# A change to a kernel

A Trainium2 kernel in raw Bass. Each change is traced through the code before it is run; then its result is given, and at the end why.

## The inputs

From the reference program:

~~~python
kernel_name = 'mk_gnn_resnorm_d4_gnn_r32_1f9c45'
~~~

The reference program's inputs, by name, type and shape:

~~~text
x: float32 [3125, 32]
src: int32 [53125]
dst: int32 [53125]
edge_attr_10: float32 [53125, 10]
edge_attr_3: float32 [53125, 3]
edge_attr_32: float32 [53125, 32]
edge_weight: float32 [53125]
L0_gnn_W1a: float32 [32, 128]
L0_gnn_b1a: float32 [128]
L0_gnn_W2a: float32 [128, 32]
L0_gnn_b2a: float32 [32]
L0_gnn_W1b: float32 [32, 128]
L0_gnn_b1b: float32 [128]
L0_gnn_W2b: float32 [128, 32]
L0_gnn_b2b: float32 [32]
L1_gnn_W1: float32 [10, 16]
L1_gnn_W2: float32 [16, 896]
L3_gnn_W_gat: float32 [32, 256]
L3_gnn_att_src: float32 [8, 32]
L3_gnn_att_dst: float32 [8, 32]
L3_gnn_bias_gat: float32 [32]
L3_gnn_w1: float32 [32, 128]
L3_gnn_b1: float32 [128]
L3_gnn_w2: float32 [128, 32]
L3_gnn_b2: float32 [32]
L3_gnn_g1: float32 [32]
L3_gnn_be1: float32 [32]
L3_gnn_g2: float32 [32]
L3_gnn_be2: float32 [32]
~~~

## The kernel

This version passes the check below. Parts that the changes do not touch are left out, as marked.

~~~python
from contextlib import ExitStack
import numpy as np
import concourse.bass as bass
from concourse import mybir
ALU = mybir.AluOpType
ACT = mybir.ActivationFunctionType
F32 = mybir.dt.float32
BF16 = mybir.dt.bfloat16
F16 = mybir.dt.float16
I32 = mybir.dt.int32
AX = mybir.AxisListType
N, E, D = 3125, 53125, 32
HID = 128
HEADS = 8
P = 128
TILES = 8
GROUP = P * TILES
# ... lines 18 to 21 left out
NB = -(-(N + 1 + P) // P)
NT = NB * P
# ... lines 24 to 26 left out
CH = 2
QUARTS, NARROW = 4, 32
assert NG % 2 == 0 and NB % CH == 0
MUL, MOUT, FEAT = 16, 8, 80
# ... lines 31 to 38 left out
        self.nc, self.ctx, self.ins = nc, ctx, ins
# ... lines 40 to 49 left out
    def sb(self, name, shape, dt=F32, ctx=None):
        return (ctx or self.ctx).enter_context(self.nc.sbuf_tensor(name, shape, dt))
    def ps(self, name, ctx, shape=(P, 512), dt=F32):
        return ctx.enter_context(self.nc.psum_tensor(name, list(shape), dt))
# ... lines 54 to 129 left out
def act_match_at(act, t, at, row, g, off, step):
    step(act.activation(off[:].rearrange("p u e -> p (u e)"), row[:], ACT.Square, bias=t.node_neg[:, bass.ds(g, 1)]))
    return act.activation(at[:].rearrange("p u e -> p e u"), off[:].rearrange("p u e -> p (u e)").rearrange(
        "p (e u) -> p e u", u=TILES), ACT.Relu, bias=1.0, scale=-1.0)
def act_match_of(act, t, of, g, off, step):
    for u in range(TILES):
        ins = act.activation(off[:, u, :], t.iota_f[:], ACT.Square,
                             bias=t.rel_neg[:, bass.ds(g, 1), u:u + 1].rearrange("p g u -> p (g u)"))
    step(ins)
    return act.activation(of[:], off[:], ACT.Relu, bias=1.0, scale=-1.0)
# ... lines 140 to 153 left out
def setup(k, t):
# ... lines 155 to 157 left out
    with ExitStack() as ctx:
# ... lines 159 to 161 left out
        loads = [
            (t.ident[:], ins["ident"]), (t.tri[:], ins["tri"]), (t.spill[:], ins["spill"]),
# ... lines 164 to 188 left out
def windows(k, t):
# ... lines 190 to 194 left out
    with ExitStack() as ctx:
# ... lines 196 to 207 left out
        part = k.sb("win_part", [P, 1], F32, ctx)
        block = ctx.enter_context(nc.Block())
        @block.sync
        def _(sp):
# ... lines 212 to 220 left out
            sp.dma_start(t.first[:], ins["first"]).then_inc(loaded, 16)
# ... lines 222 to 232 left out
        def _(dve):
# ... lines 234 to 252 left out
            step(dve, dve.tensor_copy(t.first16[:], t.first[:, 0:1]))
# ... lines 254 to 265 left out
            step(dve, dve.tensor_scalar(part[:], t.spill[:], -float(SPILL), None, ALU.add))
            step(dve, dve.tensor_scalar(t.node[:], lo, part[:, 0:1], None, ALU.add))
# ... lines 268 to 272 left out
def mlp(k, tag, xT_name, xT_ap, nets, prepare=None):
    nc = k.nc
    n = len(nets)
    loaded = k.sem(f"{tag}_loaded")
    hid_done, relu_done = k.sems(f"{tag}_hid", n), k.sems(f"{tag}_relu", n)
    out_done, add_done = k.sems(f"{tag}_out", n), k.sems(f"{tag}_add", n)
    with ExitStack() as ctx:
        w1 = [k.sb(f"{tag}_w1_{i}", [D, HID], F32, ctx) for i in range(n)]
# ... lines 281 to 290 stand in the diff
        def _(sp):
            if xT_ap is None:
                sp.dma_start(xT[:], k.ins[xT_name]).then_inc(loaded, 16)
            for i, (a, b, c, d, _) in enumerate(nets):
                sp.dma_start(w1[i][:], k.ins[a]).then_inc(loaded, 16)
                sp.dma_start(b1[i][:], k.ins[b].rearrange("(h o) -> h o", o=1)).then_inc(loaded, 16)
                sp.dma_start(w2[i][:], k.ins[c]).then_inc(loaded, 16)
                sp.dma_start(b2[i][:], k.ins[d].partition_broadcast(P)).then_inc(loaded, 16)
        @block.tensor
# ... lines 300 to 336 stand in the diff
        rest = k.sb("l0t_rest", [P, 2, NB, D], F32, ctx)
        block = ctx.enter_context(k.nc.Block())
        @block.sync
        def _(sp):
            sp.dma_start(rows_of(t.h2), h2[:]).then_inc(stored, 16)
# ... lines 342 to 347 left out
def l0_edges_general(k, t, ctx):
    nc, ins = k.nc, k.ins
    loaded, tick, sp_tick = k.sems("l0_loaded", 2), k.sem("l0_tick"), k.sem("l0_sp_tick")
    gathered, mul_done, mm_done = k.sems("l0_gathered", 4), k.sems("l0_mul", 4), k.sems("l0_mm", 4)
# ... lines 352 to 362 left out
    before = k.sb("l0_before", [P, TILES, P], F32, ctx)
# ... lines 364 to 368 left out
    ps = [k.ps(f"l0_ps{q}", ctx, (P, 2, QUAD, 2 * D)) for q in range(4)]
# ... lines 370 to 403 left out
        def add(s, q, u):
            b, c = q // 2, QUAD * (q % 2) + u
            pool.indirect_dma_start(
                out=table[s][:], out_offset=bass.IndirectOffsetOnAxis(ap=to[s][b][:, c:c + 1], axis=0),
                in_=rows[q][:, side[s], u, :], in_offset=None, compute_op=ALU.add).then_inc(added[s], 16)
# ... lines 409 to 440 left out
    def _(dve):
        for q in range(4):
            dve.sem_inc(mul_done[q], 1)
        with dve.Fori(0, NITER) as i:
            for b in range(2):
# ... lines 446 to 466 left out
                for half in range(2):
                    q, c = 2 * b + half, QUAD * half
# ... lines 469 to 474 left out
    def _(act):
# ... lines 476 to 479 left out
        with act.Fori(0, NITER) as i:
            for b in range(2):
# ... lines 482 to 485 left out
                for half in range(2):
                    q = 2 * b + half
                    act.wait_ge(mm_done[q], i + 2)
                    act.wait_ge(rows_free[q], i + 1)
                    act.copy(rows[q][:], ps[q][:]).then_inc(rows_ready[q], 1)
# ... lines 491 to 505 left out
def l0_edges_windows(k, t, ctx):
# ... lines 507 to 510 left out
    fetched, sig_done, mul_done, mm_done = k.sem("w0_fetched"), k.sem("w0_sig"), k.sem("w0_mul"), k.sem("w0_mm")
    part_done, rest_done, ranked = k.sems("w0_part", 3), k.sems("w0_rest", 2), k.sem("w0_ranked")
    hid_done, relu_done = k.sem("w0_hid"), k.sem("w0_relu")
# ... lines 514 to 521 left out
    assert BC * CHUNKS == BLOCKS
# ... lines 523 to 527 left out
    w1 = k.sb("w0_w1", [TILES * 10, TILES * MUL], F32, ctx)
# ... lines 529 to 542 left out
    p_fetch, p_src, p_dst, p_hid = (k.ps(f"w0_p_{name}", ctx) for name in ("fetch", "src", "dst", "hid"))
# ... lines 544 to 548 left out
    def _(sp):
# ... lines 550 to 562 left out
        for u in range(TILES):
            sp.dma_start(w1[u * 10:(u + 1) * 10, u * MUL:(u + 1) * MUL], ins["L1_W1"]).then_inc(wts, 16)
# ... lines 565 to 609 left out
    def _(dve):
        dve.memset(blank16[:], 0.0).then_inc(dve_step, 1)
        dve.memset(w1[:], 0.0).then_inc(dve_step, 1)
        def pick(b, c):
            for j in range(BC):
                ins_ = dve.tensor_scalar(oh[c][:, j, :], row_s[b][:], t.node_id[:, c * BC + j:c * BC + j + 1], None,
                                         ALU.is_equal)
            ins_.then_inc(oh_done, 1)
# ... lines 618 to 621 left out
        for c in range(CHUNKS):
            pick(0, c)
        match_at(0)
        with dve.Fori(0, NITER) as i:
            for b in range(2):
# ... lines 627 to 632 left out
                def ahead(c):
                    dve.wait_ge(oh_used, g * CHUNKS + (c + 1))
                    pick(1 - b, c)
# ... lines 636 to 654 left out
                step(dve.scalar_tensor_tensor(
                    out=away[:], in0=p_rank, scalar=t.first[:, 1:2],
# ... lines 657 to 661 left out
    def _(act):
        act.sem_inc(rows_free, 1)
        act.sem_inc(rows_ready, 1)
        act.sem_inc(relu_done, 1)
        def sigmoid(g, b, turn):
            act.wait_ge(loaded[b], turn * (16 * LOADS))
            act.activation(msg[b][:, :, D:2 * D], feat[b][:].rearrange("p (u d) -> p u d", d=D),
                           ACT.Sigmoid).then_inc(sig_done, 1)
        def squares(g, rows, neg):
            for u in range(TILES):
                ins_ = act.activation(off[:, u, :], rows(u), ACT.Square,
                                      bias=neg[:, bass.ds(g, 1), u:u + 1].rearrange("p g u -> p (g u)"))
            ins_.then_inc(act_step, 1)
        def match_eq(g, b):
            squares(g, lambda u: row_s[b][:, u * P:(u + 1) * P], t.src_neg)
            act.wait_ge(act_step, g * 2 + 1)
            act.activation(eq[b][:], off[:], ACT.Relu, bias=1.0, scale=-1.0).then_inc(eq_done, 1)
        def match_of(g, b):
            squares(g, lambda u: t.lanes16[:], t.rel_neg)
            act.wait_ge(act_step, g * 2 + 2)
            act.activation(of[b][:], off[:], ACT.Relu, bias=1.0, scale=-1.0).then_inc(of_done, 1)
# ... lines 683 to 686 left out
        with act.Fori(0, NITER) as i:
            for b in range(2):
# ... lines 689 to 691 left out
                act.copy(parts[b][:, 0], msg[b][:]).then_inc(part_done[0], 1)
                act.wait_ge(hid_done, g + 1)
                act.activation(t.hid[:, bass.ds(g * TILES, TILES), :],
                               p_hid[:, 0:TILES * MUL].rearrange("p (u c) -> p u c", c=MUL), ACT.Relu,
                               scale=HID_SCALE).then_inc(relu_done, 1)
                act.wait_ge(rest_done[0], g + 1)
                act.copy(parts[b][:, 1], rest[0][:]).then_inc(part_done[1], 1)
# ... lines 699 to 701 left out
                act.copy(parts[b][:, 2], rest[1][:]).then_inc(part_done[2], 1)
# ... lines 703 to 710 left out
                act.copy(rows_s[b][:], p_src[:].rearrange("p (u d) -> p u d", d=2 * D)).then_inc(rows_ready, 1)
    @block.tensor
    def _(pe):
# ... lines 714 to 738 left out
        def hidden(b, nth):
            pe.wait_ge(relu_done, nth)
            pe.matmul(p_hid[:, 0:TILES * MUL], emb[b][:], w1[:], start=True, stop=True).then_inc(hid_done, 1)
# ... lines 742 to 746 left out
        with pe.Fori(0, NITER) as i:
            for b in range(2):
# ... lines 749 to 766 left out
                pe.matmul(p_dst[:, 0:2 * D], t.ident[:], cur[b][:], start=False, stop=True).then_inc(mm_done, 1)
# ... lines 768 to 854 left out
def l1_edges_general(k, t, ctx):
# ... lines 856 to 859 left out
    turned, hid_done, turn_copied, relu_done = k.sem("l1_turned"), k.sem("l1_hid"), k.sem("l1_turn_copied"), k.sem("l1_relu")
    g_done, prod_done, sum_done = k.sem("l1_g"), k.sem("l1_prod"), k.sem("l1_sum")
    tanh_done, msg_done = k.sem("l1_tanh"), k.sem("l1_msg")
    mm_done, rows_ready, rows_free = k.sems("l1_mm", 4), k.sems("l1_rows", 4), k.sems("l1_rows_free", 4)
# ... lines 864 to 873 left out
    w1 = k.sb("l1_w1", [10, MUL], F32, ctx)
# ... lines 875 to 880 left out
    hid = [k.sb(f"l1_hid{i}", [P, QUAD, MUL], F32, ctx) for i in range(2)]
# ... lines 882 to 888 left out
    p_turn, p_hid, p_sum = (k.ps(f"l1_p{n}", ctx) for n in ("turn", "hid", "sum"))
# ... lines 890 to 896 left out
    def _(sp):
# ... lines 898 to 904 left out
        sp.dma_start(w1[:], ins["L1_W1"]).then_inc(wts, 16)
# ... lines 906 to 927 left out
        def add(q, u):
            b, c = q // 2, QUAD * (q % 2) + u
            pool.indirect_dma_start(
                out=t.l1_dst[:], out_offset=bass.IndirectOffsetOnAxis(ap=to[b][:, c:c + 1], axis=0),
                in_=rows[q][:, u, :], in_offset=None, compute_op=ALU.add).then_inc(added, 16)
# ... lines 933 to 958 left out
    def _(dve):
# ... lines 960 to 979 left out
        first = [0]
        def first_step(ins_):
            first[0] += 1
            ins_.then_inc(dve_step, 1)
            dve.wait_ge(dve_step, first[0])
        dots(0, 0, 0, 32 * QUAD, first_step)
        with dve.Fori(0, NITER) as i:
            for q in range(4):
                b, half, c = q // 2, q % 2, QUAD * (q % 2)
# ... lines 989 to 994 left out
                def multiply(u):
                    n = i * (4 * QUAD) + (q * QUAD + u)
                    dve.wait_ge(g_done, n + 1)
                    dve.tensor_tensor(prod[u][:], p_g[u % 2][:, :, 0:HALF].rearrange("p a (x c) -> p a x c", c=MUL),
                                      over(hid[q % 2][:, u, :].unsqueeze(1).unsqueeze(1), [P, 2, HALF // MUL, MUL]),
                                      ALU.mult).then_inc(prod_done, 1)
# ... lines 1001 to 1005 left out
                dve.wait_ge(relu_done, i * 4 + (q + 1))
# ... lines 1007 to 1038 left out
    def _(act):
# ... lines 1040 to 1051 left out
        def turn(nth, n):
            act.wait_ge(hid_done, n)
            act.activation(hid[nth % 2][:].rearrange("p t c -> p (t c)"), p_hid[:, 0:QUAD * MUL], ACT.Relu,
                           scale=HID_SCALE).then_inc(relu_done, 1)
            act.wait_ge(turned, n)
            act.copy(featT[nth % 2][0:FEAT], p_turn[0:FEAT, :]).then_inc(turn_copied, 1)
# ... lines 1058 to 1060 left out
        with act.Fori(0, NITER) as i:
            for q in range(4):
# ... lines 1063 to 1069 left out
                act.copy(rows[q][:], p_sum[:, 0:QUAD * D].rearrange("p (t d) -> p t d", d=D)).then_inc(rows_ready[q], 1)
    @block.tensor
    def _(pe):
# ... lines 1073 to 1075 left out
        def turn(q, nth, feat_turn):
            b, c = q // 2, q % 2
            for u in range(QUAD):
                mm = pe.matmul(p_hid[:, u * MUL:(u + 1) * MUL], emb[b][:, (c * QUAD + u) * P:(c * QUAD + u + 1) * P],
                               w1[:], start=True, stop=True)
            mm.then_inc(hid_done, 1)
            pe.wait_ge(dots_done[q], feat_turn)
            pe.wait_ge(comps_done[q], feat_turn)
            for u in range(QUAD):
                mm = pe.transpose(p_turn[0:FEAT, u * P:(u + 1) * P],
                                  feat[nth % 2][:, u].rearrange("p s f -> p (s f)"), t.ident[:])
            mm.then_inc(turned, 1)
# ... lines 1088 to 1119 left out
def l1_edges_windows(k, t, ctx):
# ... lines 1121 to 1125 left out
    turned, turn_copied, g_done, prod_done, sum_done = (
        k.sem("w1_turned"), k.sem("w1_turn_copied"), k.sem("w1_g"), k.sem("w1_prod"), k.sem("w1_sum"))
    act_step, pool_step = k.sem("w1_act"), k.sem("w1_pool")
    tanh_done, msg_done, mm_done, dve_step = k.sem("w1_tanh"), k.sem("w1_msg"), k.sem("w1_mm"), k.sem("w1_dve")
# ... lines 1130 to 1184 left out
    def _(pool):
# ... lines 1186 to 1190 left out
        def messages(i, q):
            g, c = i * 2 + q // 2, QUAD * (q % 2)
            turn = i * 4 + (q + 1)
# ... lines 1194 to 1196 left out
            pool.wait_ge(mm_done, turn)
# ... lines 1198 to 1202 left out
            pool.wait_ge(tanh_done, turn)
# ... lines 1204 to 1241 left out
    def _(dve):
# ... lines 1243 to 1264 left out
        def match_at(g, b, turn):
            dve.wait_ge(loaded[b], turn * (16 * LOADS))
            dve.tensor_scalar(at[b][:].rearrange("p u e -> p (u e)"), row[b][:], t.lane[:, 0:1], None,
                              ALU.is_equal).then_inc(at_done, 1)
        first = [0]
        def first_step(ins_):
            first[0] += 1
            ins_.then_inc(dve_step, 1)
            dve.wait_ge(dve_step, first[0])
        match_at(0, 0, 1)
        dots(0, 0, 0, 16 * QUAD, 1, first_step)
        with dve.Fori(0, NITER) as i:
            for q in range(4):
                b, half, c = q // 2, q % 2, QUAD * (q % 2)
# ... lines 1279 to 1284 left out
                def multiply(u):
                    n = i * (4 * QUAD) + (q * QUAD + u)
                    dve.wait_ge(g_done, n * 2 + 2)
                    dve.tensor_tensor(prod[u][:], p_g[u % 2][:, :, 0:HALF].rearrange("p a (x c) -> p a x c", c=MUL),
                                      over(t.hid[:, bass.ds(n, 1), :].unsqueeze(1), [P, 2, HALF // MUL, MUL]),
                                      ALU.mult).then_inc(prod_done, 1)
# ... lines 1291 to 1319 left out
    def _(act):
# ... lines 1321 to 1324 left out
        def place(q, nth):
            act.wait_ge(fetched, nth)
            act.copy(xg[q][:, :, 1, :], p_fetch[q % 2][:, 0:QUAD * D].rearrange("p (t d) -> p t d", d=D)).then_inc(placed, 1)
# ... lines 1328 to 1335 left out
        def turn(nth, n):
            act.wait_ge(turned, n)
            act.copy(featT[nth % 2][:], p_turn[:]).then_inc(turn_copied, 1)
        def match_of(g, b, half, n):
            for u in range(half * QUAD, half * QUAD + QUAD):
                ins_ = act.activation(off[:, u - half * QUAD, :], t.iota_f[:], ACT.Square,
                                      bias=t.rel_neg[:, bass.ds(g, 1), u:u + 1].rearrange("p g u -> p (g u)"))
# ... lines 1343 to 1359 left out
        with act.Fori(0, NITER) as i:
            for q in range(4):
# ... lines 1362 to 1372 left out
                if q % 2 == 1:
                    act.wait_ge(mm_done, i * 4 + (q + 3))
                    act.wait_ge(rows_free, i * 2 + (b + 1))
                    act.copy(rows[b][:], p_sum[:, b * D:(b + 1) * D]).then_inc(rows_ready, 1)
    @block.tensor
    def _(pe):
# ... lines 1379 to 1388 left out
        def turn(q, nth, feat_turn):
            pe.wait_ge(dots_done[q], feat_turn)
            pe.wait_ge(comps_done[q], feat_turn)
            for u in range(QUAD):
                mm = pe.transpose(p_turn[:, u * P:(u + 1) * P], feat[nth % 2][:, u], t.ident[:])
            mm.then_inc(turned, 1)
# ... lines 1395 to 1472 left out
def l2_edges_general(k, t, ctx):
    nc, ins = k.nc, k.ins
    loaded, tick, sp_tick = k.sems("l2_loaded", 2), k.sem("l2_tick"), k.sem("l2_sp_tick")
    gathered, mul_done, mm_done = k.sems("l2_gathered", 4), k.sems("l2_mul", 4), k.sems("l2_mm", 4)
# ... lines 1477 to 1479 left out
    W = D + 1
# ... lines 1481 to 1487 left out
    ps = [k.ps(f"l2_ps{q}", ctx) for q in range(4)]
# ... lines 1489 to 1548 left out
    def _(dve):
# ... lines 1550 to 1552 left out
        with dve.Fori(0, NITER) as i:
            for b in range(2):
# ... lines 1555 to 1561 left out
                for half in range(2):
                    q, c = 2 * b + half, QUAD * half
# ... lines 1564 to 1570 left out
    def _(act):
# ... lines 1572 to 1575 left out
        with act.Fori(0, NITER) as i:
            for q in range(4):
                act.wait_ge(mm_done[q], i + 2)
                act.wait_ge(rows_free[q], i + 1)
                act.copy(rows[q][:], ps[q][:, 0:QUAD * W].rearrange("p (u w) -> p u w", w=W)).then_inc(rows_ready[q], 1)
# ... lines 1581 to 1593 left out
def l2_edges_windows(k, t, ctx):
    nc = k.nc
    loaded, tick, sp_tick = k.sems("w2_loaded", 2), k.sem("w2_tick"), k.sem("w2_sp_tick")
    at_done, eq_done, fetched, mul_done, mm_done = (
        k.sem("w2_at"), k.sem("w2_eq"), k.sem("w2_fetched"), k.sem("w2_mul"), k.sem("w2_mm"))
# ... lines 1599 to 1604 left out
    W = D + 1
    PER_BANK = 5
    BANKS = BLOCKS // PER_BANK
    assert BANKS * PER_BANK == BLOCKS
# ... lines 1609 to 1710 left out
    def _(act):
        act.sem_inc(rows_ready, 1)
        act.sem_inc(rows_free, 1)
        with act.Fori(0, NITER) as i:
            for b in range(2):
# ... lines 1716 to 1718 left out
                act.copy(parts[b][:, :, 0, :], msg[b][:]).then_inc(part_done[0], 1)
                act.wait_ge(rest_done[0], g + 1)
                act.copy(parts[b][:, :, 1, :], rest[0][:]).then_inc(part_done[1], 1)
                act.wait_ge(rest_done[1], g + 1)
                act.copy(parts[b][:, :, 2, :], rest[1][:]).then_inc(part_done[2], 1)
                act.wait_ge(rows_free, g + 1)
                act.copy(to[b][:], t.to_src[:, bass.ds(g, 1), DENSE:TILES].rearrange("p g u -> p (g u)"))
                act.wait_ge(mm_done, g + 2)
                act.copy(rows[b][:], p_src[:, 0:TABLES * W].rearrange("p (u w) -> p u w", w=W)).then_inc(rows_ready, 1)
# ... lines 1728 to 1765 left out
def turn_nodes(k, tag, t, x, xT):
    nc = k.nc
    picked, turned, copied = k.sem(f"{tag}_picked"), k.sem(f"{tag}_turned"), k.sem(f"{tag}_copied")
    with ExitStack() as ctx:
        part = k.sb(f"{tag}_part", [P, CH, D], F32, ctx)
        ps = k.ps(f"{tag}_ps", ctx)
        block = ctx.enter_context(nc.Block())
        @block.vector
        def _(dve):
            with dve.Fori(0, NB // CH) as c:
                dve.wait_ge(turned, c + 1)
                dve.tensor_copy(part[:], x[:, bass.ds(c * CH, CH), :]).then_inc(picked, 1)
        @block.tensor
        def _(pe):
            pe.sem_inc(turned, 1)
            with pe.Fori(0, NB // CH) as c:
                pe.wait_ge(picked, c + 1)
                pe.wait_ge(copied, c + 1)
                for b in range(CH):
                    mm = pe.transpose(ps[0:D, b * P:(b + 1) * P], part[:, b, :], t.ident[:])
                mm.then_inc(turned, 1)
        @block.scalar
        def _(act):
            act.sem_inc(copied, 1)
            with act.Fori(0, NB // CH) as c:
                act.wait_ge(turned, c + 2)
                act.copy(xT[:, bass.ds(c * (CH * P), CH * P)], ps[0:D, 0:CH * P]).then_inc(copied, 1)
def l3_scores(k, t, xT, a_all):
    nc, ins = k.nc, k.ins
    picked = k.sem("l3s_picked")
    loaded, dve_step, mm_done, copied, stored, done = (
        k.sem("l3s_loaded"), k.sem("l3s_dve"), k.sem("l3s_mm"), k.sem("l3s_copied"), k.sem("l3s_stored"), k.sem("l3s_done"))
    with ExitStack() as ctx:
# ... lines 1799 to 1807 stand in the diff
            sp.dma_start(wg[:], ins["L3_W_gat"].rearrange("d (h c) -> d h c", c=D)).then_inc(loaded, 16)
            for n, name in enumerate(("att_src", "att_dst")):
                sp.dma_start(att[:, n].rearrange("d h c -> d (h c)"),
                             ins[f"L3_{name}"].rearrange("h c -> (h c)").partition_broadcast(D)).then_inc(loaded, 16)
            sp.wait_ge(done, 1)
            sp.dma_start(rows_of(t.x3), x_a[:]).then_inc(stored, 16)
            sp.wait_ge(stored, 16)
        @block.vector
        def _(dve):
            step = chained(dve_step)
# ... lines 1818 to 1848 stand in the diff
    gathered, kept, spread = k.sems("l3m_gathered", 4), k.sems("l3m_kept", 4), k.sems("l3m_spread", 4)
    read, put = k.sem("l3m_read"), k.sems("l3m_put", QUAD)
    eq_done, diag_done, mm_done, red_done, new_done = (
        k.sems("l3m_eq", 2), k.sem("l3m_diag"), k.sem("l3m_mm"), k.sem("l3m_red"), k.sem("l3m_new"))
    consts, dve_step = k.sem("l3m_consts"), k.sem("l3m_step")
    LOADS = 3
    W = D + HEADS
# ... lines 1856 to 1866 left out
    ps = [k.ps(f"l3m_ps{n}", ctx, (P, HEADS, P)) for n in range(2)]
# ... lines 1868 to 1929 left out
    def _(dve):
# ... lines 1931 to 1933 left out
        step(dve, dve.tensor_scalar(low[:], t.ident[:], LOWEST, None, ALU.mult))
# ... lines 1935 to 1937 left out
        with dve.Fori(0, NITER) as i:
            for q in range(4):
# ... lines 1940 to 1948 left out
                def spread_out(u):
                    n = i * 16 + (q * QUAD + u)
                    dve.wait_ge(mm_done, n + 1)
                    ins_ = dve.tensor_tensor(diag[u % 2][:], over(t.ident[:].unsqueeze(1), [P, HEADS, P]),
# ... lines 1953 to 1970 left out
    def _(act):
        for q in range(4):
            act.sem_inc(kept[q], 1)
        with act.Fori(0, NITER) as i:
            for q in range(4):
                act.wait_ge(gathered[q], (i + 1) * (16 * QUAD))
                act.copy(t.x_edge[:, bass.ds(i * 16 + q * QUAD, QUAD), :], xg[q][:]).then_inc(kept[q], 1)
# ... lines 1978 to 1994 left out
def l3_max_windows(k, t, ctx):
# ... lines 1996 to 1998 left out
    neq_done, turned, copied, mm_done, red_done = (
# ... lines 2000 to 2003 left out
    W = D + HEADS
    PARTS = 3
    K = PARTS * HEADS
# ... lines 2007 to 2009 left out
    low, ident = k.sb("m_low", [P, P], BF16, ctx), k.sb("m_ident", [P, P], BF16, ctx)
    pick_f, pick = k.sb("m_pick_f", [K, HEADS], F32, ctx), k.sb("m_pick", [P, HEADS, P], BF16, ctx)
# ... lines 2012 to 2014 left out
    aT = [k.sb(f"m_aT{b}", [P, GROUP], BF16, ctx) for b in range(2)]
# ... lines 2016 to 2018 left out
    ps = [k.ps(f"m_ps{n}", ctx, (P, 2, 512)) for n in range(2)]
# ... lines 2020 to 2023 left out
    def _(sp):
# ... lines 2025 to 2027 left out
        sp.dma_start(pick_f[:], ins["pick"]).then_inc(filled, 16)
# ... lines 2029 to 2075 left out
    def _(dve):
# ... lines 2077 to 2079 left out
        step(dve, dve.tensor_scalar(low[:], t.ident[:], LOWEST, None, ALU.mult))
        step(dve, dve.tensor_copy(ident[:], t.ident[:]))
        step(dve, dve.memset(pick[:], 0.0))
        step(dve, dve.tensor_copy(pick[0:K], over(pick_f[:].unsqueeze(2), [K, HEADS, P])))
        for b in range(2):
            step(dve, dve.memset(aT[b][:], 0.0))
        STEPS = 4
        def prepare(g, b, turn, count):
# ... lines 2088 to 2091 left out
            a, pt = xg[b][:, :, D:W], parts[b]
            dve.wait_ge(gathered[b], turn * (16 * TILES))
            step(dve.tensor_copy(pt[:, :, 0, :], a))
            step(dve.tensor_tensor(rest[:, 0], a, pt[:, :, 0, :], ALU.subtract))
            step(dve.tensor_copy(pt[:, :, 1, :], rest[:, 0]))
            step(dve.tensor_tensor(rest[:, 1], rest[:, 0], pt[:, :, 1, :], ALU.subtract))
            dve.tensor_copy(pt[:, :, 2, :], rest[:, 1]).then_inc(split_done[b], 1)
# ... lines 2099 to 2112 left out
    def _(act):
        def differ(g, b, turn):
            act.wait_ge(loaded[b], turn * (16 * LOADS))
            act.activation(neq[b][:].rearrange("p u e -> p e u"), row[b][:].rearrange("p (e u) -> p e u", u=TILES),
                           ACT.Square, bias=t.node_neg[:, bass.ds(g, 1)]).then_inc(neq_done, 1)
        differ(0, 0, 1)
        act.wait_ge(consts, 6)
        act.wait_ge(turned, 1)
        act.copy(aT[0][0:K], p_turn[:]).then_inc(copied, 1)
        with act.Fori(0, NITER) as i:
            for b in range(2):
                g = i * 2 + b
                act.wait_ge(gathered[b], (i + 1) * (16 * TILES))
                act.copy(t.x_edge[:, bass.ds(g * TILES, TILES), :], xg[b][:]).then_inc(kept[b], 1)
                act.wait_ge(mm_done, g * HEADS + 1)
                differ(g + 1, 1 - b, i + (b + 1))
                act.wait_ge(turned, g + 2)
                act.copy(aT[1 - b][0:K], p_turn[:]).then_inc(copied, 1)
    @block.tensor
    def _(pe):
        pe.wait_ge(consts, 6)
        pe.sem_inc(red_done, 2)
        def turn(b, nth):
            pe.wait_ge(split_done[b], nth)
            for u in range(TILES):
                mm = pe.transpose(p_turn[:, u * P:(u + 1) * P], parts[b][:, u].rearrange("p a h -> p (a h)"), ident[:])
            mm.then_inc(turned, 1)
        turn(0, 1)
        with pe.Fori(0, NITER) as i:
            for b in range(2):
                g = i * 2 + b
                pe.wait_ge(copied, g + 1)
                pe.wait_ge(neq_done, g + 1)
                for h in range(HEADS):
                    if h == 5:
                        turn(1 - b, i + (b + 1))
                    pe.wait_ge(red_done, g * HEADS + (h + 1))
                    for half in range(2):
                        pe.matmul(ps[h % 2][:, half, :], pick[:, h, :], aT[b][:, half * 512:(half + 1) * 512],
                                  start=True, stop=False)
                        mm = pe.matmul(ps[h % 2][:, half, :], low[:],
                                       neq[b][:, half * 4:half * 4 + 4, :].rearrange("p u e -> p (u e)"),
# ... lines 2155 to 2157 left out
def l3_max_narrow(k, t, ctx):
# ... lines 2159 to 2161 left out
    neq_done, turned, copied, mm_done, red_done = (
# ... lines 2163 to 2167 left out
    W = D + HEADS
    PARTS = 3
    K = PARTS * HEADS
    PASSES = 2
    HP = HEADS // PASSES
    R = QUARTS * NARROW // HP
    assert HP * NARROW == P and GROUP // QUARTS == TILES * R
    idx = [k.sb(f"n_idx{b}", [P, TILES], I32, ctx) for b in range(2)]
    row = [k.sb(f"n_row{b}", [P, GROUP], F16, ctx) for b in range(2)]
    ident = k.sb("n_ident", [P, P], BF16, ctx)
    lane_neg = k.sb("n_lane_neg", [P, 1], F32, ctx)
    pick_f = k.sb("n_pick_f", [K, HEADS], F32, ctx)
    pick = k.sb("n_pick", [P, PASSES, HP, NARROW], BF16, ctx)
# ... lines 2181 to 2189 left out
    ps = [k.ps(f"n_ps{n}", ctx, (P, QUARTS, GROUP // QUARTS)) for n in range(PASSES)]
# ... lines 2191 to 2194 left out
    def _(sp):
# ... lines 2196 to 2201 left out
        sp.dma_start(pick_f[:], ins["pick"]).then_inc(filled, 16)
        for hp in range(HP):
            sp.dma_start(fold[hp * NARROW:(hp + 1) * NARROW], ins["ident"][0:NARROW, 0:NARROW]).then_inc(filled, 16)
# ... lines 2205 to 2236 left out
    def _(dve):
# ... lines 2238 to 2259 left out
        def prepare(b, turn, step):
            a, pt = xg[b][:, :, D:W], parts[b]
            dve.wait_ge(gathered[b], turn * (16 * TILES))
# ... lines 2263 to 2266 left out
            dve.tensor_copy(pt[:, :, 2, :], rest[:, 1]).then_inc(split_done[b], 1)
# ... lines 2268 to 2295 left out
    def _(act):
        def differ(b, turn):
            act.wait_ge(loaded[b], turn * (16 * LOADS))
            act.activation(mv[b][NARROW:2 * NARROW], row[b][NARROW:2 * NARROW], ACT.Square,
                           bias=lane_neg[NARROW:2 * NARROW, 0:1]).then_inc(neq_done, 1)
        act.wait_ge(consts, 5)
        differ(0, 1)
        act.wait_ge(turned, 1)
        act.copy(mv[0][0:K], p_turn[:]).then_inc(copied, 1)
        with act.Fori(0, NITER) as i:
            for b in range(2):
                g = i * 2 + b
                act.wait_ge(gathered[b], (i + 1) * (16 * TILES))
                act.copy(t.x_edge[:, bass.ds(g * TILES, TILES), :], xg[b][:]).then_inc(kept[b], 1)
                act.wait_ge(mm_done, g * PASSES)
                differ(1 - b, i + (b + 1))
                act.wait_ge(turned, g + 2)
                act.copy(mv[1 - b][0:K], p_turn[:]).then_inc(copied, 1)
    @block.tensor
    def _(pe):
        pe.wait_ge(consts, 11)
        def turn(b, nth):
            pe.wait_ge(split_done[b], nth)
            for u in range(TILES):
                mm = pe.transpose(p_turn[:, u * P:(u + 1) * P], parts[b][:, u].rearrange("p a h -> p (a h)"), ident[:])
            mm.then_inc(turned, 1)
        turn(0, 1)
        with pe.Fori(0, NITER) as i:
            for b in range(2):
                g = i * 2 + b
                pe.wait_ge(copied, g + 1)
                pe.wait_ge(neq_done, g + 1)
                edges = mv[b][0:2 * NARROW].rearrange("k (u q r) -> k q u r", u=TILES, q=QUARTS)
                for a in range(PASSES):
                    pe.wait_ge(red_done, g * PASSES)
                    for n in range(QUARTS):
                        mm = pe.matmul(ps[a][:, n, :], pick[0:2 * NARROW, a].rearrange("k h n -> k (h n)"), edges[:, n],
                                       start=True, stop=True)
                    mm.then_inc(mm_done, 1)
                turn(1 - b, i + (b + 1))
# ... lines 2336 to 2342 left out
        for j in range(NB):
            mm = pe.transpose(p_top[:, j * HEADS:(j + 1) * HEADS], top[:, j * P:(j + 1) * P], t.ident[0:HEADS, 0:HEADS])
# ... lines 2345 to 2388 left out
def l3_edges_general(k, t, ctx):
    nc, ins = k.nc, k.ins
    loaded, tick, sp_tick = k.sems("l3_loaded", 2), k.sem("l3_tick"), k.sem("l3_sp_tick")
    gathered, used, mm_done = k.sems("l3_gathered", 4), k.sems("l3_used", 4), k.sems("l3_mm", 4)
# ... lines 2393 to 2396 left out
    W = HEADS * D + HEADS
# ... lines 2398 to 2407 left out
    ps = [k.ps(f"l3_ps{n}", ctx, (P, QUAD, 512)) for n in range(2)]
# ... lines 2409 to 2497 left out
    def _(act):
# ... lines 2499 to 2502 left out
        with act.Fori(0, NITER) as i:
            for q in range(4):
# ... lines 2505 to 2509 left out
                act.copy(rows[q][:], ps[q % 2][:, :, 0:W]).then_inc(rows_ready[q], 1)
# ... lines 2511 to 2523 left out
def l3_edges_windows(k, t, ctx):
# ... lines 2525 to 2527 left out
    al_done, exp_done, msg_done, mm_done = k.sem("w3_al"), k.sem("w3_exp"), k.sem("w3_msg"), k.sem("w3_mm")
# ... lines 2529 to 2531 left out
    W = HEADS * D + HEADS
# ... lines 2533 to 2572 left out
    def _(dve):
# ... lines 2574 to 2577 left out
        def match_at(b, turn):
            dve.wait_ge(loaded[b], turn * (16 * LOADS))
# ... lines 2580 to 2608 left out
    def _(act):
# ... lines 2610 to 2614 left out
        def sums(g, b):
            act.wait_ge(mm_done, g + 2)
            act.wait_ge(rows_free, g + 1)
            act.copy(rows[b][:], p_sum[b][:, 0:W]).then_inc(rows_ready, 1)
# ... lines 2619 to 2627 left out
    def _(pe):
        pe.sem_inc(mm_done, 1)
        def fetch(b, nth):
            pe.wait_ge(at_done, nth)
            for u in range(TILES):
                for part in range(3):
                    mm = pe.matmul(p_dm[b][:, u * 2 * HEADS:(u + 1) * 2 * HEADS], at[b][:, u, :], win[b][:, part, :],
                                   start=(part == 0), stop=(part == 2))
# ... lines 2636 to 2649 left out
def l3_attend(k, t, h, self_w):
    nc, ins = k.nc, k.ins
    loaded, dve_step, norm_done = k.sem("l3a_loaded"), k.sem("l3a_dve"), k.sem("l3a_norm")
    picked, turned, copied, mm_done, out_done = (
        k.sem("l3a_picked"), k.sem("l3a_turned"), k.sem("l3a_copied"), k.sem("l3a_mm"), k.sem("l3a_out"))
    var_ready, std_ready = k.sem("l3a_var"), k.sem("l3a_std")
    HC = HEADS * D
    with ExitStack() as ctx:
# ... lines 2658 to 2668 stand in the diff
        def _(sp):
            sp.dma_start(a[0][:], rows_of(t.l3_dst)).then_inc(loaded, 16)
            for hd in range(HEADS):
                sp.dma_start(wg[D * (hd % 4):D * (hd % 4 + 1), hd // 4, :],
                             ins["L3_W_gat"][:, hd * D:(hd + 1) * D]).then_inc(loaded, 16)
# ... lines 2674 to 2676 left out
        def _(dve):
            step = chained(dve_step)
            dve.wait_ge(loaded, 16 * LOADS)
            den = a[0][:, :, HC:HC + HEADS]
# ... lines 2681 to 2684 left out
            step(dve, dve.tensor_tensor(a[0][:, :, 0:HC], a[0][:, :, 0:HC], a[1][:, :, 0:HC], ALU.add))
            step(dve, dve.tensor_scalar(den, den, 1e-16, None, ALU.add))
            step(dve, dve.reciprocal(den, den))
            step(dve, dve.tensor_scalar(den, den, 1.0 / HEADS, None, ALU.mult))
            for hd in range(HEADS):
# ... lines 2690 to 2701 stand in the diff
            step(dve, dve.tensor_tensor(h[:], h[:], over(vecs[:, 1:2, :], [P, NB, D]), ALU.mult))
# ... lines 2703 to 2731 stand in the diff
        k.sem("fin_loaded"), k.sem("fin_dve"), k.sem("fin_var"), k.sem("fin_std"), k.sem("fin_done"), k.sem("fin_stored"))
    with ExitStack() as ctx:
        vecs = k.sb("fin_vecs", [P, 2, D], F32, ctx)
        c, q, st = (k.sb("fin_c", [P, NB, D], F32, ctx), k.sb("fin_q", [P, NB, D], F32, ctx),
                    k.sb("fin_st", [P, 4, NB], F32, ctx))
# ... lines 2737 to 2761 left out
def l3(k, t, out):
# ... lines 2763 to 2767 left out
    with ExitStack() as ctx:
        self_w = k.sb("self_w", [P, NB, HEADS], F32, outer)
        t.x_edge = k.sb("x_edge", [P, NG * TILES, D + HEADS], F32, ctx)
        with ExitStack() as c0:
            a_all = k.sb("a_all", [P, NB, 2 * HEADS], F32, c0)
            t.l3_mx = k.sb("l3_mx", [P, NB, HEADS], F32, c0)
            with ExitStack() as c1:
                xT = k.sb("l3_xT", [D, NT], F32, c1)
                turn_nodes(k, "l3t", t, t.x, xT)
                l3_scores(k, t, xT, a_all)
# ... lines 2778 to 2782 left out
    with ExitStack() as ctx:
        h, ff = k.sb("l3_h", [P, NB, D], F32, ctx), k.sb("l3_ff", [P, NB, D], F32, ctx)
        l3_attend(k, t, h, self_w)
        xT = k.sb("l3_hT", [D, NT], F32, ctx)
        turn_nodes(k, "l3u", t, h, xT)
        mlp(k, "l3f", None, xT, [("L3_w1", "L3_b1", "L3_w2", "L3_b2", ff)])
# ... lines 2789 to 2791 left out
def program(nc, ins, out, upto=99):
    with ExitStack() as ctx:
        k = Kit(nc, ctx, ins)
        t = Tables()
        t.ident, t.tri = k.sb("ident", [P, P]), k.sb("tri", [P, P])
# ... lines 2797 to 2820 left out
        t.first, t.first16 = k.sb("first", [P, 2]), k.sb("first16", [P, 1], BF16)
# ... lines 2822 to 2826 left out
        t.hid = k.sb("hid", [P, NG * TILES, MUL], F32, hid_ctx)
        with ExitStack() as c0:
            t.h1, h2 = k.sb("h1", [P, NB, D], F32, c0), k.sb("h2", [P, NB, D], F32, c0)
            mlp(k, "l0m", "xT", None, [("L0_W1a", "L0_b1a", "L0_W2a", "L0_b2a", t.h1),
# ... lines 2831 to 2866 left out
def layouts(inputs):
# ... lines 2868 to 2875 left out
    first = np.stack([2.0 ** order, 2.0 ** np.maximum(order + 1.0, -126.0)], axis=1).astype(np.float32)
# ... lines 2877 to 2880 left out
    out = {
        "src_row": rows_by_tile(padded(a("src"), el, N)), "dst_row": rows_by_tile(padded(a("dst"), el, N)),
        "x_rows": x, "xT": np.ascontiguousarray(x.T),
# ... lines 2884 to 2887 left out
        "iota": np.arange(P, dtype=np.int32), "pick": np.tile(np.eye(HEADS, dtype=np.float32), (3, 1)),
        "ident": np.eye(P, dtype=np.float32), "tri": np.tril(np.ones((P, P), np.float32), -1),
# ... lines 2890 to 2894 left out
        "first": first,
# ... lines 2896 to 2901 left out
    for name in ("W_gat", "att_src", "att_dst", "bias_gat", "w1", "b1", "w2", "b2", "g1", "be1", "g2", "be2"):
# ... lines 2903 to 2914 left out
~~~

## The check

Each version is built for the chip and then run in the instruction-level simulator with its race detector on. The run must end, and the outputs must be finite and agree with the reference within bounds. A version can fail by a data race, a semaphore race, a deadlock, NaN or inf, wrong values, a read of memory that it has not written, or a refusal by the build. The simulator fills memory that was never written with NaN and refuses most reads of bytes that still belong to an earlier tile. The race detector takes semaphore waits and drains, with what follows from them, as order. Queue order serves between TensorE's matmuls and transposes, except in the row-tile case below; on another engine it does not order a compute instruction's write after an earlier compute instruction's read, whatever the distance. It also counts as data races, when nothing orders them, two engines on one PSUM bank and 32-partition quadrant, reads included; two matmuls from different row tiles of one tiling mode into one bank and quadrant; and two Pool instructions in which different Q7 cores both read or both write the same 16 partitions, the cores being counted from each operand's start partition. A wait on an engine's compute instruction covers its earlier compute instructions. Most reads of SBUF or PSUM bytes last written under another tensor's name are refused, padding included.

## Change 1, to the kernel above

~~~diff
--- before.py
+++ after.py
@@ -281,10 +281,12 @@
         b1 = [k.sb(f"{tag}_b1_{i}", [HID, 1], F32, ctx) for i in range(n)]
         w2 = [k.sb(f"{tag}_w2_{i}", [HID, D], F32, ctx) for i in range(n)]
         b2 = [k.sb(f"{tag}_b2_{i}", [P, D], F32, ctx) for i in range(n)]
-        hid = [k.sb(f"{tag}_h{i}", [HID, CH * P], F32, ctx) for i in range(n)]
-        ph = [k.ps(f"{tag}_ph{i}", ctx) for i in range(n)]
-        po = [k.ps(f"{tag}_po{i}", ctx) for i in range(n)]
+        hid = [[k.sb(f"{tag}_h{i}_{h}", [HID, CH * P], F32, ctx) for h in range(2)] for i in range(n)]
+        ph = [[k.ps(f"{tag}_ph{i}_{h}", ctx) for h in range(2)] for i in range(n)]
+        po = [[k.ps(f"{tag}_po{i}_{h}", ctx) for h in range(2)] for i in range(n)]
         block = ctx.enter_context(nc.Block())
+        LAST = NB // CH - 1
+        assert LAST % 2 == 0
         n_loads = 4 * n + (xT_ap is None)
         xT = k.sb(f"{tag}_xT", [D, NT], F32, ctx) if xT_ap is None else xT_ap
         @block.sync
@@ -300,37 +302,57 @@
         def _(pe):
             pe.wait_ge(loaded, 16 * n_loads)
             for i in range(n):
-                pe.sem_inc(out_done[i], 1)
-            with pe.Fori(0, NB // CH) as c:
+                pe.sem_inc(out_done[i], 2)
+            def hidden(c, h, first):
                 for i in range(n):
-                    pe.matmul(ph[i][:, 0:CH * P], w1[i][:], xT[:, bass.ds(c * (CH * P), CH * P)],
+                    if not first:
+                        pe.wait_ge(relu_done[i], c)
+                    pe.matmul(ph[i][h][:, 0:CH * P], w1[i][:], xT[:, bass.ds(c * (CH * P), CH * P)],
                               start=True, stop=True).then_inc(hid_done[i], 1)
+            def output(c, h):
                 for i in range(n):
-                    pe.wait_ge(relu_done[i], c + 1)
+                    pe.wait_ge(relu_done[i], c + 2)
                     pe.wait_ge(add_done[i], c + 1)
                     for b in range(CH):
-                        mm = pe.matmul(po[i][:, b * D:(b + 1) * D], hid[i][:, b * P:(b + 1) * P], w2[i][:],
-                                       start=True, stop=True)
+                        mm = pe.matmul(po[i][h][:, b * D:(b + 1) * D], hid[i][h][:, b * P:(b + 1) * P],
+                                       w2[i][:], start=True, stop=True)
                     mm.then_inc(out_done[i], 1)
+            hidden(0, 0, True)
+            with pe.Fori(0, LAST // 2) as r:
+                for h in range(2):
+                    hidden(r * 2 + (h + 1), 1 - h, False)
+                    output(r * 2 + h, h)
+            output(LAST, 0)
         @block.scalar
         def _(act):
             act.wait_ge(loaded, 16 * n_loads)
-            with act.Fori(0, NB // CH) as c:
+            for i in range(n):
+                act.sem_inc(relu_done[i], 1)
+            def relu(c, h):
                 for i in range(n):
                     act.wait_ge(hid_done[i], c + 1)
                     act.wait_ge(out_done[i], c + 1)
-                    act.activation(hid[i][:], ph[i][:, 0:CH * P], ACT.Relu, bias=b1[i][:, 0:1]).then_inc(relu_done[i], 1)
+                    act.activation(hid[i][h][:], ph[i][h][:, 0:CH * P], ACT.Relu,
+                                   bias=b1[i][:, 0:1]).then_inc(relu_done[i], 1)
+            with act.Fori(0, LAST // 2) as r:
+                for h in range(2):
+                    relu(r * 2 + h, h)
+            relu(LAST, 0)
         @block.vector
         def _(dve):
             dve.wait_ge(loaded, 16 * n_loads)
             for i in range(n):
-                dve.sem_inc(add_done[i], 1)
-            with dve.Fori(0, NB // CH) as c:
+                dve.sem_inc(add_done[i], 2)
+            def add(c, h):
                 for i in range(n):
-                    dve.wait_ge(out_done[i], c + 2)
+                    dve.wait_ge(out_done[i], c + 3)
                     dve.tensor_tensor(nets[i][4][:, bass.ds(c * CH, CH), :],
-                                      po[i][:, 0:CH * D].rearrange("p (b d) -> p b d", d=D),
+                                      po[i][h][:, 0:CH * D].rearrange("p (b d) -> p b d", d=D),
                                       over(b2[i][:].unsqueeze(1), [P, CH, D]), ALU.add).then_inc(add_done[i], 1)
+            with dve.Fori(0, LAST // 2) as r:
+                for h in range(2):
+                    add(r * 2 + h, h)
+            add(LAST, 0)
 def l0_tables(k, t, h2):
     split, stored = k.sem("l0t_split"), k.sem("l0t_stored")
     with ExitStack() as ctx:
@@ -1799,9 +1821,11 @@
         wg = k.sb("l3s_wg", [D, HEADS, D], F32, ctx)
         att = k.sb("l3s_att", [D, 2, HEADS, D], F32, ctx)
         va = k.sb("l3s_va", [D, 2, HEADS], F32, ctx)
-        part = k.sb("l3s_part", [D, CH * P], F32, ctx)
+        part = [k.sb(f"l3s_part{h}", [D, CH * P], F32, ctx) for h in range(2)]
+        LAST = NB // CH - 1
+        assert LAST % 2 == 0
         x_a = k.sb("l3s_x_a", [P, NB, D + HEADS], F32, ctx)
-        ps = k.ps("l3s_ps", ctx)
+        ps = [k.ps(f"l3s_ps{h}", ctx) for h in range(2)]
         block = ctx.enter_context(nc.Block())
         @block.sync
         def _(sp):
@@ -1818,31 +1842,43 @@
             dve.wait_ge(loaded, 48)
             step(dve, dve.tensor_tensor(att[:], att[:], over(wg[:].unsqueeze(1), [D, 2, HEADS, D]), ALU.mult))
             step(dve, dve.tensor_reduce(va[:], att[:], AX.X, ALU.add))
-            dve.sem_inc(copied, 1)
-            with dve.Fori(0, NB // CH) as c:
-                dve.wait_ge(mm_done, c + 2)
+            dve.sem_inc(copied, 2)
+            def store(c, h):
+                dve.wait_ge(mm_done, c + 3)
                 dve.tensor_copy(a_all[:, bass.ds(c * CH, CH), :],
-                                ps[:, 0:CH * 16].rearrange("p (b a) -> p b a", b=CH)).then_inc(copied, 1)
-            dve.wait_ge(copied, NB // CH + 1)
+                                ps[h][:, 0:CH * 16].rearrange("p (b a) -> p b a", b=CH)).then_inc(copied, 1)
+            with dve.Fori(0, LAST // 2) as r:
+                for h in range(2):
+                    store(r * 2 + h, h)
+            store(LAST, 0)
+            dve.wait_ge(copied, LAST + 3)
             step(dve, dve.tensor_copy(x_a[:, :, 0:D], t.x[:]))
             step(dve, dve.tensor_copy(x_a[:, :, D:D + HEADS], a_all[:, :, 0:HEADS]))
             dve.sem_inc(done, 1)
         @block.scalar
         def _(act):
-            act.sem_inc(mm_done, 1)
-            with act.Fori(0, NB // CH) as c:
+            act.sem_inc(mm_done, 2)
+            def pick(c, h):
                 act.wait_ge(mm_done, c + 1)
-                act.copy(part[:], xT[:, bass.ds(c * (CH * P), CH * P)]).then_inc(picked, 1)
+                act.copy(part[h][:], xT[:, bass.ds(c * (CH * P), CH * P)]).then_inc(picked, 1)
+            with act.Fori(0, LAST // 2) as r:
+                for h in range(2):
+                    pick(r * 2 + h, h)
+            pick(LAST, 0)
         @block.tensor
         def _(pe):
             pe.wait_ge(dve_step, 2)
-            with pe.Fori(0, NB // CH) as c:
+            def score(c, h):
                 pe.wait_ge(copied, c + 1)
                 pe.wait_ge(picked, c + 1)
                 for b in range(CH):
-                    mm = pe.matmul(ps[:, b * 16:(b + 1) * 16], part[:, b * P:(b + 1) * P],
+                    mm = pe.matmul(ps[h][:, b * 16:(b + 1) * 16], part[h][:, b * P:(b + 1) * P],
                                    va[:].rearrange("d s h -> d (s h)"), start=True, stop=True)
                 mm.then_inc(mm_done, 1)
+            with pe.Fori(0, LAST // 2) as r:
+                for h in range(2):
+                    score(r * 2 + h, h)
+            score(LAST, 0)
 def l3_max_general(k, t, ctx):
     nc, ins = k.nc, k.ins
     loaded, tick, sp_tick = k.sems("l3m_loaded", 2), k.sem("l3m_tick"), k.sem("l3m_sp_tick")
@@ -2658,11 +2694,13 @@
         a = [k.sb(f"l3a_s{n}", [P, NB, HC + HEADS], F32, ctx) for n in range(2)]
         wg = k.sb("l3a_wg", [P, 2, D], F32, ctx)
         vecs = k.sb("l3a_vecs", [P, 3, D], F32, ctx)
-        part = k.sb("l3a_part", [P, CH, HC], F32, ctx)
-        aT = k.sb("l3a_aT", [P, CH * 2, P], F32, ctx)
+        part = [k.sb(f"l3a_part{h}", [P, CH, HC], F32, ctx) for h in range(2)]
+        aT = [k.sb(f"l3a_aT{h}", [P, CH * 2, P], F32, ctx) for h in range(2)]
         c, q, st = (k.sb("l3a_c", [P, NB, D], F32, ctx), k.sb("l3a_q", [P, NB, D], F32, ctx),
                     k.sb("l3a_st", [P, 4, NB], F32, ctx))
-        pt, po = k.ps("l3a_pt", ctx, (P, CH * 2, P)), k.ps("l3a_po", ctx)
+        pt, po = [k.ps(f"l3a_pt{h}", ctx, (P, CH * 2, P)) for h in range(2)], [k.ps(f"l3a_po{h}", ctx) for h in range(2)]
+        LAST = NB // CH - 1
+        assert LAST % 2 == 0
         block = ctx.enter_context(nc.Block())
         LOADS = 1 + HEADS + 3
         @block.sync
@@ -2690,12 +2728,16 @@
                 step(dve, dve.tensor_tensor(a[1][:, :, hd * D:(hd + 1) * D], a[0][:, :, hd * D:(hd + 1) * D],
                                             over(a[0][:, :, HC + hd:HC + hd + 1], [P, NB, D]), ALU.mult))
             dve.sem_inc(norm_done, 1)
-            dve.sem_inc(out_done, 1)
-            with dve.Fori(0, NB // CH) as n:
-                dve.wait_ge(mm_done, n + 2)
+            dve.sem_inc(out_done, 2)
+            def store(n, o):
+                dve.wait_ge(mm_done, n + 3)
                 dve.tensor_copy(h[:, bass.ds(n * CH, CH), :],
-                                po[:, 0:CH * D].rearrange("p (b d) -> p b d", b=CH)).then_inc(out_done, 1)
-            dve.wait_ge(out_done, NB // CH + 1)
+                                po[o][:, 0:CH * D].rearrange("p (b d) -> p b d", b=CH)).then_inc(out_done, 1)
+            with dve.Fori(0, LAST // 2) as r:
+                for o in range(2):
+                    store(r * 2 + o, o)
+            store(LAST, 0)
+            dve.wait_ge(out_done, LAST + 3)
             step(dve, dve.tensor_tensor(h[:], h[:], over(vecs[:, 0:1, :], [P, NB, D]), ALU.add))
             step(dve, dve.tensor_tensor(h[:], h[:], t.x[:], ALU.add))
             layer_norm(dve, step, h[:], h[:], c[:], q[:], st, var_ready, std_ready, 1)
@@ -2703,29 +2745,47 @@
             step(dve, dve.tensor_tensor(h[:], h[:], over(vecs[:, 2:3, :], [P, NB, D]), ALU.add))
         @block.scalar
         def _(act):
+            act.sem_inc(copied, 1)
             act.wait_ge(norm_done, 1)
-            with act.Fori(0, NB // CH) as n:
+            def pick(n, o):
+                act.copy(part[o][:], a[1][:, bass.ds(n * CH, CH), 0:HC]).then_inc(picked, 1)
+            def turn_copy(n, o):
+                act.wait_ge(turned, n + 2)
                 act.wait_ge(mm_done, n + 1)
-                act.copy(part[:], a[1][:, bass.ds(n * CH, CH), 0:HC]).then_inc(picked, 1)
-                act.wait_ge(turned, n + 1)
-                act.copy(aT[:], pt[:]).then_inc(copied, 1)
+                act.copy(aT[o][:], pt[o][:]).then_inc(copied, 1)
+            pick(0, 0)
+            with act.Fori(0, LAST // 2) as r:
+                for o in range(2):
+                    act.wait_ge(turned, r * 2 + (o + 1))
+                    pick(r * 2 + (o + 1), 1 - o)
+                    turn_copy(r * 2 + o, o)
+            turn_copy(LAST, 0)
             std_of(act, st, var_ready, std_ready, 1)
         @block.tensor
         def _(pe):
-            pe.sem_inc(mm_done, 1)
-            with pe.Fori(0, NB // CH) as n:
+            pe.sem_inc(mm_done, 2)
+            pe.sem_inc(turned, 1)
+            def turn(n, o):
                 pe.wait_ge(picked, n + 1)
                 for b in range(CH):
                     for half in range(2):
-                        mm = pe.transpose(pt[:, 2 * b + half, :], part[:, b, half * P:(half + 1) * P], t.ident[:])
+                        mm = pe.transpose(pt[o][:, 2 * b + half, :], part[o][:, b, half * P:(half + 1) * P], t.ident[:])
                 mm.then_inc(turned, 1)
-                pe.wait_ge(copied, n + 1)
+            def multiply(n, o):
+                pe.wait_ge(copied, n + 2)
                 pe.wait_ge(out_done, n + 1)
                 for b in range(CH):
                     for half in range(2):
-                        mm = pe.matmul(po[:, b * D:(b + 1) * D], aT[:, 2 * b + half, :], wg[:, half, :],
-                                       start=(half == 0), stop=(half == 1))
+                        mm = pe.matmul(po[o][:, b * D:(b + 1) * D], aT[o][:, 2 * b + half, :],
+                                       wg[:, half, :], start=(half == 0), stop=(half == 1))
                 mm.then_inc(mm_done, 1)
+            turn(0, 0)
+            with pe.Fori(0, LAST // 2) as r:
+                for o in range(2):
+                    pe.wait_ge(copied, r * 2 + (o + 1))
+                    turn(r * 2 + (o + 1), 1 - o)
+                    multiply(r * 2 + o, o)
+            multiply(LAST, 0)
 def finish(k, t, h, ff, out):
     nc, ins = k.nc, k.ins
     loaded, dve_step, var_ready, std_ready, done, stored = (
~~~

### Trace

1. Diff inventory, in order.
   - `mlp` buffers: `hid`, `ph` and `po` become `[i][h]` pairs, with `LAST = NB // CH - 1` and an even-`LAST` assertion.
   - `mlp` PE: `out_done` is seeded with 2, and `hidden` runs one chunk ahead of `output`.
   - `mlp` ACT: `relu_done` gains a seed of 1, and `relu(c, h)` is used.
   - `mlp` DVE: `add_done` is seeded with 2, and `add` waits `c + 3`.
   - `l3_scores`: `part` and `ps` are doubled, `copied` and `mm_done` are seeded with 2, and the waits shift.
   - `l3_attend` buffers: `part`, `aT`, `pt` and `po` are doubled.
   - `l3_attend` engines: `out_done` and `mm_done` are seeded with 2, `copied` and `turned` with 1, and `pick` and `turn` run ahead.

2. Trip counts. N + 1 + P = 3254, so NB = 26, NT = 3328 and NB // CH = 13. `LAST` = 12, so both the assertion and `NB % CH == 0` hold. `Fori(0, 6)` with h in 0, 1 covers chunks 0 to 11, and the tail covers 12 in slot 0. In `mlp`, `hidden` covers 0 first, then 1 to 12. At r = 5, h = 1 it is `hidden(12, 0)`, the slot the tail uses. The last access is `xT[:, 3072:3328]`, which is in bounds.

3. PSUM space. One `k.ps` is 512 fp32, one 2 KiB bank. The printed `l0m` call names `t.h1` and the companion `h2`, so n = 2: 4 banks of `ph` and 4 of `po`, 8 in total, exactly the eight the Trainium skill's PSUM page gives. The rest of the call is left out; a third net is not shown, and every printed PSUM allocation is scoped by a context. `l3f` uses 4, `l3_scores` 2, and `l3_attend` 4, since `(P, 4, 128)` fp32 is one bank. SBUF growth is 1 KiB per net, 1 KiB in scores and 4 KiB in attend (`part` 2 KiB, `aT` 2 KiB). It is small, and the total cannot be formed.

4. Can `hidden` overwrite a `ph` slot before ACT has read it? `pe.wait_ge(relu_done[i], c)` applies with relu_done = 1 + completed relus. `hidden(1)` waits 1, met by the seed, and writes the untouched slot 1. `hidden(2)` waits 2, so relu 0 has left slot 0. `hidden(7)` waits 7, six relus, 0 to 5, with slot 1 last read by relu 5. `hidden(12)` waits 12, relus 0 to 10. Each count lands exactly on c - 2.

5. Can ACT overwrite `hid` while PE reads it? `relu(c)` waits `out_done[i] >= c + 1` with a seed of 2. c = 0 and 1 are met by the seed; c = 2 needs 3, so output 0 is done; c = 12 needs 13, outputs 0 to 10. The reader of slot h is output c - 2. The data side is `hid_done >= c + 1`, so hidden 0 to c are complete. This also orders the second ACT write to a slot after the first, because output c - 2 itself waited for relu c - 2.

6. Does `output` read finished data and a free bank? It waits `relu_done >= c + 2`, c + 1 relus, 0 to c. It waits `add_done >= c + 1`, seed 2: output 0 and 1 pass, output 2 needs 3, add 0, and output 12 needs 13, adds 0 to 10. `add(c)` waits `out_done >= c + 3`: 3 at c = 0 and 15 at c = 12, which is 2 + 13. Data is ready every time. No bank is shared by two engines at once, as slots are separate banks.

7. Could the one-ahead order in `mlp` lock? PE runs hidden 0, hidden 1, output 0, hidden 2, output 1. Relu 0 needs hidden 0 and the seed; relu 1 needs hidden 1 and the seed. Hidden 2 needs relu 0, and output 1 needs relu 1. Relu 2 needs hidden 2 and output 0. No wait points to a later chunk, and hidden c + 1, which PE issues before output c, waits for nothing later than relu c - 1. The tail `output(12, 0)` needs relu_done 14 = 1 + 13, and relu 12 needs hidden 12 and output 10, both issued earlier.

8. Seeds in `mlp`. `out_done` is raised only by PE, `relu_done` only by ACT, `add_done` only by DVE. Each seed precedes that engine's own completions, so each threshold is crossed by one known increment.

9. `l3_scores` has `mm_done` raised by two engines: ACT seeds 2 and PE adds one per score. Can a PE increment meet a wait meant for the seed? PE cannot issue score 0 before `picked >= 1`, which comes from an ACT copy after the seed. Hence 1 and 2 always come from ACT, and 3 upward from PE. `pick(1)` waits 2, already held even if score 0 lands meanwhile. `pick(2)` waits 3, score 0, the last reader of `part[0]`. `pick(12)` waits 13, scores 0 to 10. No ambiguity arises.

10. The rest of `l3_scores`. `score(c)` waits `copied >= c + 1`: score 2 needs 3, store 0, freeing `ps[0]`. `picked >= c + 1` gives the data. `store(c)` waits `mm_done >= c + 3`: 3, then 9 at c = 6, then 15 at c = 12. DVE's last wait is `LAST + 3` = 15 = 2 + 13, so `a_all` is complete before `x_a` copies it. `va` is covered by `dve_step >= 2`.

11. `l3_attend`, `part` and `pt`. ACT's trip m waits turned >= m + 1, seed 1, so turns 0 to m - 1 are complete. `pick(m + 1)` then writes the slot turn m - 1 read. At m = 0 the slot is fresh; at m = 1 turned 2 means turn 0; at m = 11 turned 12 means turns 0 to 10. PE waits copied >= m + 1, seed 1, so turn copies 0 to m - 1 are complete before `turn(m + 1)` writes the other `pt` bank, last read by copy m - 1. `turn` also waits `picked >= n + 1`. Exact again.

12. `l3_attend`, `aT` and `po`. `turn_copy(n)` waits turned >= n + 2 (turns 0 to n) and mm_done >= n + 1, seed 2 (multiplies 0 to n - 2, the last reader of that `aT`). `multiply(n)` waits copied >= n + 2 and out_done >= n + 1, which frees `po` after store n - 2. `store(n)` waits mm_done >= n + 3, and the final wait is 15. The four matmuls still form two start/stop groups, closed one after the other in disjoint columns, so the flag clearing on the skill's PSUM page costs no partial sum.

13. Order in attend: PE turn 0, turn 1, multiply 0; ACT pick 0, pick 1, copy 0. Copy 0 needs turn 0, turn 1 needs pick 1, and pick 1 needs only the seed. The tail copy 12 needs turned 14 = 1 + 13 and multiply 10. `wg` and `a[1]` reach PE and ACT through `loaded`, `norm_done` and `picked`. Comprehension variables named `h` do not replace the tensor argument `h`, and the store helper uses `o`.

14. The riskiest new access is `pick(m + 1)` writing `part[1 - o]` while PE may be transposing; `act.wait_ge(turned, r * 2 + (o + 1))` closes it. The eight-bank total in `l0m` is the remaining exposure and fits on the printed lines. The forecast is a pass.

Verdict before the run: it passes the check (chance of passing: 92 in 100).

### Result

The version passed the check.

## Why change 1 passed

A near version failed with a data race:

~~~text
PsumBankConflict: PSUM bank conflict (core 0): Activation READ(l0m_ph0) and the earlier PE WRITE(l0m_ph0) both use PSUM bank 0, partitions 0-31, and nothing orders them: the earlier instruction is PE instruction #3 and engine Activation is only synchronized with PE instructions through #1.
Prior Instruction I-233 :  PE Matmult out=[dt.float32@l0m_ph0_set+256:[[512, 128], [1, 256]]] in=[dt.float32@l0m_xT_set:R[PE_tmp_231][[3328, 32], [1, 256]], dt.float32@l0m_w1_0_set:[[128, 32], [1, 128]]] start_tensor_calc=True stop_tensor_calc=True tile_size=(32, 128) tile_position=(0, 0)  update:S[l0m_hid0]++1
[cut]
~~~

From that version to this one (the hunks that bear on the fault; 6 others are left out):

~~~diff
--- before.py
+++ after.py
@@ -283,6 +283,6 @@
         b2 = [k.sb(f"{tag}_b2_{i}", [P, D], F32, ctx) for i in range(n)]
         hid = [[k.sb(f"{tag}_h{i}_{h}", [HID, CH * P], F32, ctx) for h in range(2)] for i in range(n)]
-        ph = [k.ps(f"{tag}_ph{i}", ctx) for i in range(n)]
-        po = [k.ps(f"{tag}_po{i}", ctx) for i in range(n)]
+        ph = [[k.ps(f"{tag}_ph{i}_{h}", ctx) for h in range(2)] for i in range(n)]
+        po = [[k.ps(f"{tag}_po{i}_{h}", ctx) for h in range(2)] for i in range(n)]
         block = ctx.enter_context(nc.Block())
         LAST = NB // CH - 1
@@ -308,5 +308,5 @@
                     if not first:
                         pe.wait_ge(relu_done[i], c)
-                    pe.matmul(ph[i][:, h * CH * P:(h + 1) * CH * P], w1[i][:], xT[:, bass.ds(c * (CH * P), CH * P)],
+                    pe.matmul(ph[i][h][:, 0:CH * P], w1[i][:], xT[:, bass.ds(c * (CH * P), CH * P)],
                               start=True, stop=True).then_inc(hid_done[i], 1)
             def output(c, h):
@@ -315,5 +315,5 @@
                     pe.wait_ge(add_done[i], c + 1)
                     for b in range(CH):
-                        mm = pe.matmul(po[i][:, (h * CH + b) * D:(h * CH + b + 1) * D], hid[i][h][:, b * P:(b + 1) * P],
+                        mm = pe.matmul(po[i][h][:, b * D:(b + 1) * D], hid[i][h][:, b * P:(b + 1) * P],
                                        w2[i][:], start=True, stop=True)
                     mm.then_inc(out_done[i], 1)
@@ -333,5 +333,5 @@
                     act.wait_ge(hid_done[i], c + 1)
                     act.wait_ge(out_done[i], c + 1)
-                    act.activation(hid[i][h][:], ph[i][:, h * CH * P:(h + 1) * CH * P], ACT.Relu,
+                    act.activation(hid[i][h][:], ph[i][h][:, 0:CH * P], ACT.Relu,
                                    bias=b1[i][:, 0:1]).then_inc(relu_done[i], 1)
             with act.Fori(0, LAST // 2) as r:
@@ -348,5 +348,5 @@
                     dve.wait_ge(out_done[i], c + 3)
                     dve.tensor_tensor(nets[i][4][:, bass.ds(c * CH, CH), :],
-                                      po[i][:, h * CH * D:(h + 1) * CH * D].rearrange("p (b d) -> p b d", d=D),
+                                      po[i][h][:, 0:CH * D].rearrange("p (b d) -> p b d", d=D),
                                       over(b2[i][:].unsqueeze(1), [P, CH, D]), ALU.add).then_inc(add_done[i], 1)
             with dve.Fori(0, LAST // 2) as r:
~~~

The easiest place to break is `hidden(r * 2 + (h + 1), 1 - h, False)`, which issues chunk c + 1 on PE while ACT may still run `relu(c, h)`. `pe.wait_ge(relu_done[i], c)` with a seed of 1 orders `hidden(c)` only after relu c - 2, so the neighbouring relu is deliberately left unordered. It is safe because `ph[i][h]` gives each parity its own 2 KiB bank.

The near version kept those waits but placed both halves in one `ph[i]`, at columns `h * CH * P`. Its message shows a PE write to `l0m_ph0_set+256` and an Activation read of `l0m_ph0`, both in bank 0, partitions 0-31. The write is `hidden(1)` for net 0 and the read is likely `relu(0)`. The columns are disjoint but the bank is the same. The rule comes from the message and from the skill's PSUM page: two engines need order by bank and quadrant, not by address.

`po[i][h]` separates `output(c + 1)` from `add(c)` in the same way, because seed 2 in `add_done` admits PE one chunk ahead of DVE. Reuse of one parity is still ordered, two chunks back. The old kernel had one buffer, and its one-chunk waits kept the engines apart. What the chip does with this version is not run. The PSUM page says the near version's overlap would be a collision there.

The trace in hindsight. The forecast was right. Steps 4 and 6 decided it: waits reach back two chunks, and "slots are separate banks" covers the neighbouring chunk. Recounted: `hidden(12)` waits 12, seed 1 plus relus 0 to 10; `add(12)` waits 15, 2 + 13; the tail `turn_copy` needs turned 14, 1 + 13. Step 14 ranked `pick(m + 1)` into `part` as riskiest, while the near run broke at the `ph` bank, which step 4 treated only as slot reuse. Step 3's count of two nets in `l0m` rested partly on left-out lines; the pass settles the doubt that the banks fit.

To carry over. When a PSUM buffer is double-buffered so that TensorE runs one chunk ahead of its reader, check that the two halves are in different banks, since waits reaching back two chunks leave neighbouring chunks unordered and disjoint columns do not help.
